# A change to a kernel

A Trainium2 kernel in raw Bass. Each change is traced through the code before it is run; then its result is given, and at the end why.

## The inputs

From the reference program:

~~~python
kernel_name = 'mk_recurrent_d2_jaxref_r8_3ecdf3'
~~~

The reference program's inputs, by name, type and shape:

~~~text
L0_attn_hidden_states: float32 [4, 512, 256]
L0_attn_in_proj_w: float32 [256, 8512]
L0_attn_conv_w: float32 [4352, 4]
L0_attn_conv_b: float32 [4352]
L0_attn_dt_bias: float32 [64]
L0_attn_A_log: float32 [64]
L0_attn_D_param: float32 [64]
L0_attn_norm_w: float32 [4096]
L0_attn_out_proj_w: float32 [4096, 256]
L0_ffn_w_gate_up: float32 [2048, 256]
L0_ffn_w_down: float32 [256, 1024]
L1_attn_Wqkv: float32 [256, 768]
L1_attn_bqkv: float32 [768]
L1_attn_Wo: float32 [256, 256]
L1_attn_bo: float32 [256]
L1_ffn_gate: float32 [256, 32]
L1_ffn_gate_up_proj: float32 [32, 256, 192]
L1_ffn_down_proj: float32 [32, 96, 256]
~~~

## The kernel

This version passes the check below. Parts that the changes do not touch are left out, as marked.

~~~python
import concourse.bass as bass
from concourse import mybir
from contextlib import ExitStack, contextmanager
F32 = mybir.dt.float32
F32R = mybir.dt.float32r
ALU = mybir.AluOpType
ACT = mybir.ActivationFunctionType
AX = mybir.AxisListType
P = 128
BATCH, SEQ, DM = 4, 512, 256
T = BATCH * SEQ
NT = T // P
KT = DM // P
CPB = SEQ // P
HEADS, HD, NS = 64, 64, 128
DI = HEADS * HD
PAIRS = HEADS // 2
DUOS = PAIRS // 2
UNITS = 2 * BATCH
EPS = 1e-5
EXPERTS, TOPK, FW = 32, 4, 96
# ... lines 22 to 28 left out
def phase_semaphores(nc, tag):
    taken = []
    def sem(name):
        taken.append(nc.alloc_semaphore(f"{tag}_{name}"))
        return taken[-1]
    yield sem
    nc.clear_and_free_semaphores(taken)
    nc.all_engine_barrier()
def split_matmuls(pe, out, w_hi, w_lo, x_hi, x_lo, seeded=False, more=False):
    n = len(w_hi)
    part = seeded or more
    for k in range(n):
        pe.matmul(out, w_hi[k], x_hi[k], start=(k == 0 and not seeded), stop=False, skip_group_check=part)
# ... lines 42 to 141 stand in the diff
                q, s = divmod(j - lag, UNITS)
# ... lines 143 to 148 stand in the diff
        slots(k)
    slots(DUOS - 1)
    slots(DUOS)
def even(stage):
    def even_units(k, j):
        if j % 2 == 0:
            stage(k, j)
    return even_units
def odd(stage):
    def odd_units(k, j):
# ... lines 159 to 165 stand in the diff
    STEPS, LAG, R = BATCH * MT, 2, 3
    CH, TILES, RAW, W = 512, 4, 4, 3 * P
    HT = T // 2
    with ExitStack() as ctx:
        sb = lambda n, s, d=F32: ctx.enter_context(nc.sbuf_tensor(f"ffn_{n}", s, d))
        sem = ctx.enter_context(phase_semaphores(nc, "ffn"))
        x = sb("x", [P, NT, DM])
        stats, mv = sb("stats", [P, NT, 6]), sb("mv", [P, NT, 2])
        veps, std, rstd, shift = (sb(n, [P, NT]) for n in ("veps", "std", "rstd", "shift"))
# ... lines 175 to 183 left out
        y, b_t = sb("y", [P, 2, SEQ]), sb("b_t", [P, SEQ])
# ... lines 185 to 187 left out
        last, last_b = sb("last", [P, NT // 2]), dt_t[:, :].rearrange("p (h c) -> p h c", h=HEADS)
# ... lines 189 to 192 left out
        side = [ctx.enter_context(nc.psum_tensor(f"ffn_side{i}", [P, SEQ], F32)) for i in range(2)]
# ... lines 194 to 202 left out
        x_in, raw_in = [sem(f"x_in{b}") for b in range(BATCH)], [sem(f"raw_in{i}") for i in range(RAW)]
        block = ctx.enter_context(nc.Block())
# ... lines 205 to 274 left out
        def _(pool):
            pool.memset(ident[:, :], 0.0).then_inc(const, 1)
            pool.memset(causal[:, :], 1.0).then_inc(const, 1)
            pool.wait_ge(const, 2)
            pool.affine_select(out=ident[:, :], in_=ident[:, :], compare_op=ALU.not_equal, fill=1.0, base=0,
                               pattern=[[-1, P]], channel_multiplier=1).then_inc(const, 1)
            pool.affine_select(out=causal[:, :], in_=causal[:, :], compare_op=ALU.is_ge, fill=0.0, base=0,
                               pattern=[[1, P]], channel_multiplier=-1).then_inc(const, 1)
            pool.memset(blank[:, :], 0.0).then_inc(blank_set, 1)
            pool.memset(keep[:, :], 1.0).then_inc(keep_done, 1)
            pool.wait_ge(keep_done, 1)
            pool.memset(chunks(keep[:, :])[:, :, 0:1], 0.0).then_inc(keep_done, 1)
        @block.tensor
        def _(pe):
            def turn(g):
                pe.wait_ge(xn_even, g + 1)
                pe.wait_ge(xn_odd, g + 1)
                wait(pe, lo_done, g - 1)
                for k in range(KT):
                    for t in range(2):
                        last = pe.transpose(side[g % 2][:, (2 * k + t) * P:(2 * k + t + 1) * P],
                                            x[:, 2 * g + t, k * P:(k + 1) * P], ident[:, :])
                last.then_inc(turned, 1)
# ... lines 298 to 341 left out
            def turn_b(b):
                pe.wait_ge(bc_ready, 2 * b + 2)
                pe.wait_ge(taps, 3 * (2 * b + 2))
                for c in range(CPB):
# ... lines 346 to 353 stand in the diff
                pe.wait_ge(ready, 1)
                for q in range(2):
# ... lines 356 to 379 left out
        def _(act):
# ... lines 381 to 383 left out
            def deviation(i, ts):
                act.wait_ge(veps_done, i + 1)
                act.activation(std[:, ts], veps[:, ts], ACT.Sqrt).then_inc(std_done, 1)
            def odd_tile(g):
                t = 2 * g + 1
                act.wait_ge(shift_done, 1 if g < 2 else 2)
                act.activation(x[:, t, :], x[:, t, :], ACT.Identity, bias=shift[:, t:t + 1], scale=rstd[:, t:t + 1])\
                   .then_inc(xn_odd, 1)
            def high(g):
                act.wait_ge(turned, g + 1)
                act.activation(xt_hi[:, :, g * 2 * P:(g + 1) * 2 * P], side[g % 2][:, :].rearrange("p (k t) -> p k t", k=KT),
                               ACT.Copy).then_inc(hi_done, 1)
# ... lines 396 to 409 left out
            def take_dt(b):
                rows = halves[b // 2][0]
                act.wait_ge(proj_dt, b + 1)
                if b == 0:
                    act.wait_ge(prm_in, 48)
                act.activation(v[rows, b % 2 * SEQ:(b % 2 + 1) * SEQ], side[b % 2][rows, :], ACT.Identity, bias=dp[rows, 0:1])\
                   .then_inc(v_ready, 1)
            def conv_first(b, s):
                act.wait_ge(proj, 2 * b + s + 1)
                wait(act, bc_ready, 2 * (b - 1) + s + 1 if b else 0)
                act.activation(y[:, s, :], side[s][:, :], ACT.Identity, bias=cp[:, s, 4:5], scale=cp[:, s, 3:4])\
                   .then_inc(conv0, 1)
            def conv_silu(b, s):
# ... lines 423 to 429 stand in the diff
                act.wait_ge(xn_even, NT // 2)
                act.wait_ge(turned, NT // 2)
                act.activation(av, v[:, :], ACT.Abs).then_inc(scal["abs"], 1)
                act.wait_ge(scal["abs"], 1)
                act.activation(av, av, ACT.Exp, scale=-1.0).then_inc(scal["exp"], 1)
# ... lines 435 to 497 left out
        def _(dve):
# ... lines 499 to 502 left out
            def statistics(i, b, e):
                ts = slice(b * CPB, e * CPB)
                for t in range(b * CPB, e * CPB):
                    if t % CPB == 0:
                        dve.wait_ge(x_in[t // CPB], 16)
                    dve.bn_stats(stats[:, t, :], x[:, t, :]).then_inc(stats_done, 1)
                dve.wait_ge(stats_done, CPB * (b + e))
                for t in range(b * CPB, e * CPB):
                    dve.bn_aggr(mv[:, t, :], stats[:, t, :]).then_inc(stats_done, 1)
                dve.wait_ge(stats_done, 2 * CPB * e)
                dve.tensor_scalar(veps[:, ts], mv[:, ts, 1], EPS, None, ALU.add).then_inc(veps_done, 1)
# ... lines 514 to 524 left out
            def low(g):
                dve.wait_ge(hi_done, g + 1)
                cols = slice(g * 2 * P, (g + 1) * 2 * P)
                dve.tensor_tensor(xt_lo[:, :, cols], side[g % 2][:, :].rearrange("p (k t) -> p k t", k=KT),
                                  xt_hi[:, :, cols].bitcast(F32), ALU.subtract).then_inc(lo_done, 1)
# ... lines 530 to 538 left out
            def conv_taps(b, s):
                dve.wait_ge(conv0, 2 * b + s + 1)
                for j in range(1, 4):
                    wait(dve, taps, 3 * (2 * b + s) + j - 1 if j > 1 else 0)
                    dve.scalar_tensor_tensor(y[:, s, j:SEQ], side[s][:, 0:SEQ - j], cp[:, s, 3 - j:4 - j], y[:, s, j:SEQ],
# ... lines 544 to 555 stand in the diff
                    dve.wait_ge(tr, 2 * f + q + 1)
                    for i in range(2):
                        src = side[q][:, :].rearrange("p (c i k e) -> p c i k e", c=CPB, i=2, e=2)[:, :, i, :, :]
# ... lines 559 to 620 left out
            for n in range(STEPS):
# ... lines 622 to 642 left out
                if n - 3 in CONV_AT:
                    take_b(CONV_AT[n - 3])
# ... lines 645 to 651 stand in the diff
        sem = ctx.enter_context(phase_semaphores(nc, "ssm"))
        pb = lambda n, s=(SEQ,): ctx.enter_context(nc.psum_tensor(f"ssm_{n}", [P, *s], F32))
        R = 4
        L = UNITS
# ... lines 656 to 658 left out
        prm = sb("prm", [P, L, 6])
# ... lines 660 to 666 stand in the diff
        xs = sb("xs", [P, R, SEQ])
        sg = sb("sg", [P, L, SEQ])
        xdt = sb("xdt", [P, R, SEQ])
        xw = sb("xw", [P, 2, SEQ - P])
        S = sb("S", [P, 2, CPB - 1, P])
        t1 = sb("t1", [P, 2, SEQ - P])
        t2 = sb("t2", [P, R, SEQ])
# ... lines 674 to 679 stand in the diff
                 "tr_done xdt_ready xw_ready d_ready exp_done m_ready yd_done st_done s1_done rec_done yo_done "
                 "t2_done t1_done hs_done h_ready sq_done acc_done out_done oacc_done "
                 "flags_done own_set zeroed relu_done wo_hi_done h_hi_done h_lo_done")
        (w_in, wo_in, w_hi_done, w_ready, wo_ready, x_ready, g_ready, conv0_done, taps_done, gate_done, xs_ready,
         tr_done, xdt_ready, xw_ready, d_ready, exp_done, m_ready, yd_done, st_done, s1_done, rec_done, yo_done,
         t2_done, t1_done, hs_done, h_ready, sq_done, acc_done, out_done, oacc_done,
# ... lines 686 to 697 stand in the diff
        @block.sync
        def _(sp):
            def weights(k, j):
                if j == 0 and not first(k):
                    wait(sp, w_ready, 2 * k - 2)
                    sp.dma_start(w_raw.rearrange("p e k n -> p e (k n)"),
                                 w_dram[bass.ds(2 * k, 2)].rearrange("e p n -> p e n")).then_inc(w_in, 16)
# ... lines 705 to 717 left out
            def cum_rows(k, j):
# ... lines 719 to 724 left out
                sp.dma_start(other[0:2, r, :, :].bitcast(F32), heads.rearrange("e s t -> s e t")).then_inc(other_in[r], 16)
                sp.dma_start(own[2:2 + 2 * CPB, r, :, :].bitcast(F32), heads.rearrange("e s (c t) -> (s c) e t", t=P))\
                  .then_inc(own_in[r], 16)
            def exp_cum(k, j):
                r, b, pair = j % R, j // 2, 2 * k + j % 2
                wait(sp, t1_done, N(k, j) - R)
                for i in range(2):
                    sp.dma_start(er[i * HD:(i + 1) * HD, r, :],
# ... lines 733 to 739 stand in the diff
                c = slice(s * P, (s + 1) * P)
                cols = slice(j // 2 * SEQ, (j // 2 + 1) * SEQ)
# ... lines 742 to 744 left out
                split_matmuls(pe, bank[:, :], [w_hi[:, j % 2, i, c] for i in range(KT)],
                              [w_lo[:, j % 2, i, c] for i in range(KT)], [xt_hi[:, i, cols] for i in range(KT)],
                              [xt_lo[:, i, cols] for i in range(KT)]).then_inc(done, 1)
# ... lines 748 to 766 left out
            def y_diag(k, j):
# ... lines 768 to 780 left out
            def states(k, j):
                n = N(k, j)
                pe.wait_ge(xw_ready, n)
# ... lines 784 to 798 stand in the diff
                n, e = N(k, j), j % 2
# ... lines 800 to 802 left out
                if e == 0:
                    wait(pe, oacc_done, BATCH * k + j // 2)
                for c in range(CPB):
                    cs = slice(c * P, (c + 1) * P)
# ... lines 807 to 814 stand in the diff
                if j < 2 and not first(k):
                    act.wait_ge(w_in, 16 * k)
                    act.wait_ge(g_ready, UNITS * k - 1 + j)
                    act.activation(w_hi[:, j, :, :], w_raw[:, j, :, :], ACT.Copy).then_inc(w_hi_done, 1)
# ... lines 819 to 825 stand in the diff
            def gate(k, j):
# ... lines 827 to 829 left out
                act.activation(sg[:, j, :], pg[:, :], ACT.Silu).then_inc(gate_done, 1)
            def conv_silu(k, j):
                n = N(k, j)
                act.wait_ge(taps_done, 3 * n)
                wait(act, t2_done, n - R)
                act.activation(xs[:, j % R, :], y[:, j % 2, :], ACT.Silu).then_inc(xs_ready, 1)
            def clamp(k, j):
                act.wait_ge(d_ready, N(k, j))
                act.activation(pd[:, :, :], pd[:, :, :], ACT.Relu).then_inc(relu_done, 1)
            def decay(k, j):
                act.wait_ge(relu_done, N(k, j))
                act.activation(pd[:, :, :], pd[:, :, :], ACT.Exp, scale=-1.0).then_inc(exp_done, 1)
            def first_state(k, j):
# ... lines 843 to 853 left out
            def h_high(k, j):
# ... lines 855 to 857 left out
                act.activation(h_hi[:, j % 2, :], h[:, j % R, :], ACT.Copy).then_inc(h_hi_done, 1)
            def squares(k, j):
                n = N(k, j)
# ... lines 861 to 868 stand in the diff
                if j < 2 and not first(k):
                    dve.wait_ge(w_hi_done, 2 * k + j - 1)
                    dve.tensor_tensor(w_lo[:, j, :, :], w_raw[:, j, :, :], w_hi[:, j, :, :].bitcast(F32), ALU.subtract)\
# ... lines 872 to 879 left out
            def conv_taps(k, j):
                n = N(k, j)
                dve.wait_ge(conv0_done, n)
                for i in range(1, 4):
                    if i > 1:
                        dve.wait_ge(taps_done, 3 * (n - 1) + i - 1)
                    dve.scalar_tensor_tensor(y[:, j % 2, i:SEQ], px[:, 0:SEQ - i], prm[:, j, 3 - i:4 - i],
                                             y[:, j % 2, i:SEQ], ALU.mult, ALU.add).then_inc(taps_done, 1)
# ... lines 888 to 894 stand in the diff
                                  pty[:, :].rearrange("p (n d) -> p n d", d=HD),
# ... lines 896 to 906 stand in the diff
                dve.wait_ge(yd_done, n)
# ... lines 908 to 923 left out
            def off_term(k, j):
                n = N(k, j)
                dve.wait_ge(yo_done, n)
                dve.wait_ge(er_in[j % R], 32 * (2 * k + j // R + 1))
                wait(dve, hs_done, n - 2)
                dve.tensor_tensor(t1[:, j % 2, :], ps[:, 0:SEQ - P], er[:, j % R, :], ALU.mult).then_inc(t1_done, 1)
            def add_out(k, j):
                if first(k) and j == 1:
                    dve.wait_ge(zeroed, 1)
                dve.wait_ge(out_done, N(k, j))
# ... lines 934 to 944 stand in the diff
                n = N(k, j)
# ... lines 946 to 967 left out
            def add_squares(k, j):
# ... lines 969 to 1042 stand in the diff
def attention_constants_phase(nc, ident_b, block_b, head_mask, later, ones, count, floor):
    with ExitStack() as ctx:
        sem = ctx.enter_context(phase_semaphores(nc, "ac"))
        s1, s2 = sem("ready"), sem("count")
        ci = ctx.enter_context(nc.sbuf_tensor("ac_ci", [P, CPB], mybir.dt.int32))
        block = ctx.enter_context(nc.Block())
        @block.gpsimd
        def _(pool):
# ... lines 1051 to 1069 left out
        def _(dve):
            dve.wait_ge(s2, 1)
            dve.tensor_copy(count[:, :], ci[:, :]).then_inc(s2, 1)
def attention_phase(nc, xt_hi, xt_lo, w_dram, b_dram, bv_dram, wo_dram, bo_dram, ident, s1_dram, meta, slot_i, xn_d, sorted_d):
    with ExitStack() as ctx:
        sb = lambda n, s, d=F32: ctx.enter_context(nc.sbuf_tensor(f"at_{n}", s, d))
        sem = ctx.enter_context(phase_semaphores(nc, "at"))
# ... lines 1077 to 1079 left out
        later, ones = sb("later", [P, P]), sb("ones", [P, P])
# ... lines 1081 to 1084 left out
        UNITS = HN * CPB
        w_raw = sb("w_raw", [P, KT, W])
        w_hi, w_lo = sb("w_hi", [P, KT, W], F32R), sb("w_lo", [P, KT, W], F32R)
        bias = sb("bias", [P, 2 * KT])
# ... lines 1089 to 1091 left out
        split = sb("split", [P, 4 * KT, SEQ], F32R)
# ... lines 1093 to 1112 left out
        pv = ctx.enter_context(nc.psum_tensor("at_pv", [P, SEQ], F32))
# ... lines 1114 to 1123 left out
        block = ctx.enter_context(nc.Block())
# ... lines 1125 to 1334 left out
            def high(b, m):
                act.wait_ge(full_done, b * 2 * KT + m + 1)
                act.activation((q_hi if m < KT else k_hi)[:, m % KT, :], full[:, m, :], ACT.Copy).then_inc(qk_hi_done, 1)
# ... lines 1338 to 1403 left out
            def low(b, m):
                dve.wait_ge(qk_hi_done, b * 2 * KT + m + 1)
                hi, lo = (q_hi, q_lo) if m < KT else (k_hi, k_lo)
                dve.tensor_tensor(lo[:, m % KT, :], full[:, m, :], hi[:, m % KT, :].bitcast(F32), ALU.subtract)\
                   .then_inc(qk_lo_done, 1)
# ... lines 1409 to 1488 left out
        sb = lambda n, s, d=F32: ctx.enter_context(nc.sbuf_tensor(f"ro_{n}", s, d))
        sem = ctx.enter_context(phase_semaphores(nc, "ro"))
# ... lines 1491 to 1500 left out
        tri, ones = sb("tri", [P, P], BF16), sb("ones", [P, P], BF16)
        one32, padded, ends = sb("one32", [P, EXPERTS]), sb("padded", [P, EXPERTS]), sb("ends", [P, EXPERTS])
# ... lines 1503 to 1512 left out
        w_in, w_hi_done, w_lo_done, product, taken, logits, step, exp_done, keep_done, sel_done, counted, const, stored = map(
            sem, "w_in w_hi_done w_lo_done product taken logits step exp_done keep_done sel_done counted const stored".split())
        block = ctx.enter_context(nc.Block())
        @block.sync
        def _(sp):
            sp.dma_start(wr[:, :, :], wg_dram.rearrange("(k p) n -> p k n", p=P)).then_inc(w_in, 16)
            sp.wait_ge(stored, 2)
            for z in range(2):
                sp.dma_start(expert_d[z], block_i[:, z:z + 1]).then_inc(stored, 16)
            sp.wait_ge(stored, 34)
# ... lines 1523 to 1563 left out
        def _(act):
            act.wait_ge(w_in, 16)
            act.activation(w_hi[:, :, :], wr[:, :, :], ACT.Copy).then_inc(w_hi_done, 1)
            for q in range(4):
                act.wait_ge(product, q + 1)
                act.activation(wt[:, q * SEQ:(q + 1) * SEQ], pw[q][0:EXPERTS, :], ACT.Copy).then_inc(taken, 1)
            act.wait_ge(step, 2)
            act.activation(l[:, :, :], l[:, :, :], ACT.Exp).then_inc(exp_done, 1)
# ... lines 1572 to 1634 left out
def experts_phase(nc, wg_dram, wu_dram, wd_dram, expert_d, rows_d, ident, y_d, x_dram, s_dram, out):
    with ExitStack() as ctx:
        sb = lambda n, s, d=F32: ctx.enter_context(nc.sbuf_tensor(f"moe_{n}", s, d))
        sem = ctx.enter_context(phase_semaphores(nc, "moe"))
# ... lines 1639 to 1641 left out
        RX, RY, EG = 3, 6, 4
        FG, RP = 2, 4
# ... lines 1644 to 1658 left out
        two = lambda n, s: [ctx.enter_context(nc.psum_tensor(f"moe_{n}{i}", s, F32)) for i in range(2)]
        px, ph, pt, py = two("px", [P, KT * P]), two("ph", [P, 2 * FW]), two("pt", [P, P]), two("py", [P, DM])
# ... lines 1661 to 1665 left out
        sent, planes_in = [sem(f"sent{i}") for i in range(RY)], [sem(f"planes_in{i}") for i in range(RP)]
        xs_in, out_sent = [sem(f"xs_in{i}") for i in range(FGROUPS)], [sem(f"out_sent{i}") for i in range(2)]
        block = ctx.enter_context(nc.Block())
# ... lines 1669 to 1820 left out
        def _(pool):
            pool.iota(sid_i[:, :], pattern=[[P, GROUPS * B]], base=1, channel_multiplier=1).then_inc(sid_done, 1)
            pool.wait_ge(sid_done, 1)
            pool.tensor_copy(sid[:, :], sid_i[:, :]).then_inc(sid_done, 1)
            for n in range(BLOCKS):
                g, i = divmod(n, B)
                pool.wait_ge(y_done, n + 1)
                pool.wait_ge(oid_done, g + 1)
                pool.indirect_dma_start(y_d, bass.IndirectOffsetOnAxis(oid[:, g % RX, i:i + 1], axis=0), y[:, n % RY, :], None,
                                        bounds_check=TOPK * T - 1, oob_is_err=False).then_inc(sent[n % RY], 16)
            for q in range(FGROUPS):
                pool.wait_ge(planes_in[q % RP], 64 * (q // RP + 1))
                pool.tensor_tensor(pl[:, q % RP, 2, :], pl[:, q % RP, 2, :], pl[:, q % RP, 3, :], ALU.add).then_inc(far_done, 1)
def recurrent_layers(nc, x, w_xg, w_bcdt, conv_bc, dt_prm, prm, w_out, f0_gate, f0_up, f0_down,
                     w_qkv, b_qk, b_v, w_o, b_o, w_router, f1_gate, f1_up, f1_down, out):
    dram = lambda n, s: nc.dram_tensor(n, s, F32).ap()
    scratch = (dram("cum_rows", [HEADS, BATCH, 2, SEQ]), dram("ecum", [HEADS, T]), dram("last", [HEADS, NT]),
               dram("tables", [P, PAIRS * BATCH * 3 * CPB * 2]))
    gate0, s1, x1, xn1 = (dram(n, [T, DM]) for n in ("gate0", "s1", "x1", "xn1"))
    sorted_d, planes = dram("sorted", [BLOCKS * P, ROW]), dram("planes", [TOPK * T, DM])
    expert_d = nc.dram_tensor("experts", [2, P, 1], mybir.dt.int32).ap()
    with ExitStack() as ctx:
        sb = lambda c, n, s, d=F32: c.enter_context(nc.sbuf_tensor(n, s, d))
        ident, causal = sb(ctx, "ident", [P, P]), sb(ctx, "causal", [P, P])
        feat = ctx.enter_context(ExitStack())
        xt_hi, xt_lo = sb(feat, "xt_hi", [P, KT, T], F32R), sb(feat, "xt_lo", [P, KT, T], F32R)
        with ExitStack() as mamba:
# ... lines 1848 to 1861 stand in the diff
        feat.close()
        experts_phase(nc, f1_gate, f1_up, f1_down, expert_d, sorted_d, ident, planes, x1, s1, out)
# ... lines 1864 to 1901 left out
~~~

## The check

Each version is built for the chip and then run in the instruction-level simulator with its race detector on. The run must end, and the outputs must be finite and agree with the reference within bounds. A version can fail by a data race, a semaphore race, a deadlock, NaN or inf, wrong values, a read of memory that it has not written, or a refusal by the build. The simulator fills memory that was never written with NaN and refuses most reads of bytes that still belong to an earlier tile.

## Change 1, to the kernel above

~~~diff
--- before.py
+++ after.py
@@ -42,100 +42,10 @@
         pe.matmul(out, w_hi[k], x_lo[k], start=False, stop=False, skip_group_check=part)
         last = pe.matmul(out, w_lo[k], x_hi[k], start=False, stop=(k == n - 1 and not more), skip_group_check=part)
     return last
-def layernorm_phase(nc, tag, x_dram, ident, xt_hi, xt_lo, x=None, xn_dram=None):
-    G = 4
-    PAIRT = NT // 2
-    with ExitStack() as ctx:
-        sb = lambda n, s, d=F32: ctx.enter_context(nc.sbuf_tensor(f"{tag}_{n}", s, d))
-        sem = ctx.enter_context(phase_semaphores(nc, tag))
-        loads = x is None
-        if loads:
-            x = sb("x", [P, NT, DM])
-        xn = sb("xn", [P, NT, DM])
-        stats = sb("stats", [P, NT, 6])
-        mv = sb("mv", [P, NT, 2])
-        veps = sb("veps", [P, NT])
-        std = sb("std", [P, NT])
-        rstd = sb("rstd", [P, NT])
-        shift = sb("shift", [P, NT])
-        pt = ctx.enter_context(nc.psum_tensor(f"{tag}_pt", [P, 4, KT, 2 * P], F32))
-        x_in = [sem(f"x_in{g}") for g in range(NT // G)]
-        stats_done, veps_done, std_done = sem("stats_done"), sem("veps_done"), sem("std_done")
-        xn_odd_done = sem("xn_odd_done")
-        xn_done, transposed, hi_done, lo_done = sem("xn_done"), sem("transposed"), sem("hi_done"), sem("lo_done")
-        xn_out = sem("xn_out")
-        block = ctx.enter_context(nc.Block())
-        xv = x_dram.rearrange("(t p) d -> p t d", p=P) if loads else None
-        @block.sync
-        def _(sp):
-            for g in range(NT // G if loads else 0):
-                sp.dma_start(x[:, g * G:(g + 1) * G, :], xv[:, g * G:(g + 1) * G, :]).then_inc(x_in[g], 16)
-            if xn_dram is not None:
-                for g in range(NT // G):
-                    sp.wait_ge(xn_done, (g + 1) * G // 2)
-                    sp.wait_ge(xn_odd_done, (g + 1) * G // 2)
-                    sp.dma_start(xn_dram.rearrange("(t p) d -> p t d", p=P)[:, g * G:(g + 1) * G, :],
-                                 xn[:, g * G:(g + 1) * G, :]).then_inc(xn_out, 16)
-                sp.wait_ge(xn_out, 16 * NT // G)
-        @block.vector
-        def _(dve):
-            for t in range(NT):
-                if loads and t % G == 0:
-                    dve.wait_ge(x_in[t // G], 16)
-                dve.bn_stats(stats[:, t, :], x[:, t, :]).then_inc(stats_done, 1)
-            dve.wait_ge(stats_done, NT)
-            for t in range(NT):
-                dve.bn_aggr(mv[:, t, :], stats[:, t, :]).then_inc(stats_done, 1)
-            dve.wait_ge(stats_done, 2 * NT)
-            dve.tensor_scalar(veps[:, :], mv[:, :, 1], EPS, None, ALU.add).then_inc(veps_done, 1)
-            dve.wait_ge(std_done, 1)
-            dve.reciprocal(rstd[:, :], std[:, :]).then_inc(veps_done, 1)
-            dve.wait_ge(veps_done, 2)
-            dve.scalar_tensor_tensor(shift[:, :], mv[:, :, 0], -1.0, rstd[:, :], ALU.mult, ALU.mult).then_inc(veps_done, 1)
-            def low_part(g):
-                dve.wait_ge(hi_done, g + 1)
-                dve.tensor_tensor(xt_lo[:, :, g * 2 * P:(g + 1) * 2 * P], pt[:, g % 4, :, :],
-                                  xt_hi[:, :, g * 2 * P:(g + 1) * 2 * P].bitcast(F32),
-                                  ALU.subtract).then_inc(lo_done, 1)
-            for g in range(PAIRT):
-                dve.tensor_scalar(xn[:, 2 * g, :], x[:, 2 * g, :], mv[:, 2 * g, 0:1], rstd[:, 2 * g:2 * g + 1],
-                                  ALU.subtract, ALU.mult).then_inc(xn_done, 1)
-                if g:
-                    low_part(g - 1)
-            low_part(PAIRT - 1)
-        @block.tensor
-        def _(pe):
-            for g in range(PAIRT):
-                pe.wait_ge(xn_done, g + 1)
-                pe.wait_ge(xn_odd_done, g + 1)
-                if g >= 4:
-                    pe.wait_ge(lo_done, g - 3)
-                for k in range(KT):
-                    for t in range(2):
-                        last = pe.transpose(pt[:, g % 4, k, t * P:(t + 1) * P],
-                                            xn[:, 2 * g + t, k * P:(k + 1) * P], ident[:, :])
-                last.then_inc(transposed, 1)
-        @block.scalar
-        def _(act):
-            act.wait_ge(veps_done, 1)
-            act.activation(std[:, :], veps[:, :], ACT.Sqrt).then_inc(std_done, 1)
-            act.wait_ge(veps_done, 3)
-            def odd_tile(g):
-                t = 2 * g + 1
-                act.activation(xn[:, t, :], x[:, t, :], ACT.Identity, bias=shift[:, t:t + 1], scale=rstd[:, t:t + 1])\
-                   .then_inc(xn_odd_done, 1)
-            odd_tile(0)
-            odd_tile(1)
-            for g in range(PAIRT):
-                act.wait_ge(transposed, g + 1)
-                act.activation(xt_hi[:, :, g * 2 * P:(g + 1) * 2 * P], pt[:, g % 4, :, :],
-                               ACT.Copy).then_inc(hi_done, 1)
-                if g + 2 < PAIRT:
-                    odd_tile(g + 2)
 def wait(eng, sem, count):
     if not isinstance(count, int) or count > 0:
         eng.wait_ge(sem, count)
-def pipeline(eng, *stages):
+def pipeline(eng, *stages, ends={}):
     def slots(k):
         for j in range(UNITS):
             for stage, lag in stages:
@@ -143,6 +53,9 @@
                 duo = k + q
                 if not isinstance(k, int) or 0 <= duo < DUOS:
                     stage(duo, s)
+            if isinstance(k, int) and k == DUOS:
+                for task, b in ends.get(j, ()):
+                    task(b)
     slots(-1)
     slots(0)
     with eng.Fori(1, DUOS - 1) as k:
@@ -159,7 +72,7 @@
         if j % 2 == 1:
             stage(k, j)
     return odd_units
-def front_phase(nc, x_dram, wg_dram, wu_dram, wd_dram, w_bcdt, conv_bc, dt_prm, ident, causal, xt_hi, xt_lo, b_tok, c_t, cb_m,
+def front_phase(nc, x_dram, wg_dram, wu_dram, wd_dram, w_bcdt, conv_bc, dt_prm, ident, causal, xt_hi, xt_lo, dyn,
                 gate_out, scratch, early, blank, sorted_d, w_xg, first_w):
     rows_d, ecum_d, last_d, tab_d = scratch
     MT = INTER // P
@@ -346,8 +259,8 @@
                     last = pe.transpose(side[0][:, c * P:(c + 1) * P], b_t[:, c * P:(c + 1) * P], ident[:, :])
                 last.then_inc(cbd, 1)
                 for c in range(CPB):
-                    t = slice((b * CPB + c) * P, (b * CPB + c + 1) * P)
-                    last = pe.matmul(side[1][:, c * P:(c + 1) * P], b_t[:, c * P:(c + 1) * P], c_t[:, t], start=True, stop=True)
+                    t = slice(c * P, (c + 1) * P)
+                    last = pe.matmul(side[1][:, t], b_t[:, t], dyn[:, b, 1, t], start=True, stop=True)
                 last.then_inc(cbd, 1)
             def turn_field(f):
                 src, ready = ((dt_t, vec["dt"]), (v, scal["wst"]))[f]
@@ -423,7 +336,7 @@
                 act.wait_ge(taps, 3 * (2 * b + s + 1))
                 if s == 0:
                     wait(act, cbd, 2 * b)
-                act.activation(b_t[:, :] if s == 0 else c_t[:, b * SEQ:(b + 1) * SEQ], y[:, s, :], ACT.Silu).then_inc(bc_ready, 1)
+                act.activation(b_t[:, :] if s == 0 else dyn[:, b, 1, :], y[:, s, :], ACT.Silu).then_inc(bc_ready, 1)
             def rates():
                 act.activation(a_neg[:, :], dp[:, 1:2], ACT.Exp).then_inc(scal["rate"], 1)
                 act.wait_ge(v_ready, BATCH)
@@ -544,12 +457,12 @@
                                              ALU.mult, ALU.add).then_inc(taps, 1)
             def take_b(b):
                 dve.wait_ge(cbd, 2 * b + 1)
-                dve.tensor_copy(b_tok[:, b * CPB:(b + 1) * CPB, :], side[0][:, :].rearrange("p (c n) -> p c n", n=NS))\
+                dve.tensor_copy(dyn[:, b, 0, :], side[0][:, :])\
                    .then_inc(cbe, 1)
             def take_cb(b):
                 dve.wait_ge(cbd, 2 * b + 2)
                 dve.wait_ge(const, 4)
-                dve.tensor_tensor(cb_m[:, b * CPB:(b + 1) * CPB, :], side[1][:, :].rearrange("p (c n) -> p c n", n=P),
+                dve.tensor_tensor(dyn[:, b, 2, :].rearrange("p (c n) -> p c n", n=P), side[1][:, :].rearrange("p (c n) -> p c n", n=P),
                                   causal[:, :].unsqueeze(1).broadcast_to([P, CPB, P]), ALU.mult).then_inc(cbe, 1)
             def take_field(f):
                 for q in range(2):
@@ -645,7 +558,8 @@
                     take_cb(CONV_AT[n - 3])
                 if n in FIELD_AT:
                     take_field(FIELD_AT[n])
-def ssm_phase(nc, xt_hi, xt_lo, w_dram, wo_dram, prm_dram, ident, b_tok, c_t, cb_m, scratch, out_acc, sq_acc, early, first_w):
+def ssm_phase(nc, xt_hi, xt_lo, w_dram, wo_dram, prm_dram, ident, dyn, scratch, out_acc, sq_acc, early, first_w,
+              x_dram, gate_dram, x1_dram, xn_dram):
     rows_d, ecum_d, last_d, tab_d = scratch
     with ExitStack() as ctx:
         sb = lambda n, s, d=F32: ctx.enter_context(nc.sbuf_tensor(f"ssm_{n}", s, d))
@@ -660,7 +574,6 @@
         tab = sb("tab", [P, L, 3, CPB * 2])
         own = sb("own", [P, 2, 2, P], F32R)
         other = sb("other", [P, 2, 2, SEQ], F32R)
-        flags = sb("flags", [P, CPB, P])
         m_t = sb("m_t", [P, R, 2, SEQ])
         er = sb("er", [P, R, SEQ - P])
         y = sb("y", [P, 2, SEQ])
@@ -674,6 +587,7 @@
         h = t2
         h_hi, h_lo = sb("h_hi", [P, 2, SEQ], F32R), sb("h_lo", [P, 2, SEQ], F32R)
         sq = sb("sq", [P, 2, SEQ])
+        flags = sq[:, 0, :].rearrange("p (c t) -> p c t", c=CPB)
         px, pg, pty, ps = (pb(n) for n in ("px", "pg", "pty", "ps"))
         pd, po = pb("pd", (2, SEQ)), pb("po", (CPB * DM,))
         names = ("w_in wo_in w_hi_done w_ready wo_ready x_ready g_ready conv0_done taps_done gate_done xs_ready "
@@ -686,12 +600,23 @@
          flags_done, own_set, zeroed, relu_done, wo_hi_done, h_hi_done, h_lo_done) = map(sem, names.split())
         prm_in, tab_in = ([sem(f"{n}{b}") for b in range(L)] for n in ("prm_in", "tab_in"))
         er_in = [sem(f"er_in{b}") for b in range(R)]
+        ends = ("ones_done sums var_done dev_done rstd_done scaled added stats_done veps_done std_done lrstd_done shift_done "
+                "xn_even xn_odd turned hi_done lo_done sent")
+        (ones_done, sums, var_done, dev_done, rstd_done, scaled, added, stats_done, veps_done, std_done, lrstd_done, shift_done,
+         xn_even, xn_odd, turned, hi_done, lo_done, sent) = map(sem, ends.split())
+        g_in, x_in = ([sem(f"{n}{b}") for b in range(BATCH)] for n in ("g_in", "x_in"))
+        ones, stats, mv = sb("ones", [P, 1]), sb("stats", [P, NT, 6]), sb("mv", [P, NT, 2])
+        var, dev, rstd, veps, std, lrstd, shift = (sb(n, [P, NT]) for n in ("var", "dev", "rstd", "veps", "std", "lrstd", "shift"))
+        g, x = ([dyn[:, b, i:i + 2, :].rearrange("p i (t d) -> p (i t) d", d=DM) for b in range(BATCH)] for i in (0, 2))
+        tiles = lambda b: slice(b * CPB, (b + 1) * CPB)
+        of_batch = lambda dram, b: dram.rearrange("(b t p) d -> b p t d", b=BATCH, p=P)[b]
+        units_of = lambda b: UNITS * (DUOS - 1) + 2 * b + 2
         own_in, other_in = ([sem(f"{n}{b}") for b in range(2)] for n in ("own_in", "other_in"))
         block = ctx.enter_context(nc.Block())
         FLAGS = 1 + 2 + 4
         def N(k, j):
             return UNITS * k + j + 1
-        def turn(k, j):
+        def uses(k, j):
             return k + 1
         def first(k):
             return isinstance(k, int) and k == 0
@@ -733,7 +658,18 @@
                                  ecum_d[bass.ds(2 * pair + i, 1), b * SEQ + P:(b + 1) * SEQ].broadcast_to([HD, SEQ - P]))\
                       .then_inc(er_in[r], 16)
             pipeline(sp, (weights, -6), (out_weights, 0), (tables, 0), (cum_rows, 2), (exp_cum, 2))
+            for b in range(BATCH):
+                sp.wait_ge(yo_done, units_of(b))
+                sp.dma_start(g[b], of_batch(gate_dram, b)).then_inc(g_in[b], 16)
+                sp.dma_start(x[b], of_batch(x_dram, b)).then_inc(x_in[b], 16)
+            for b in range(BATCH):
+                sp.wait_ge(added, b + 1)
+                sp.dma_start(of_batch(x1_dram, b), x[b]).then_inc(sent, 16)
+                sp.wait_ge(xn_even, 2 * (b + 1))
+                sp.wait_ge(xn_odd, 2 * (b + 1))
+                sp.dma_start(of_batch(xn_dram, b), g[b]).then_inc(sent, 16)
             sp.wait_ge(early, 16)
+            sp.wait_ge(sent, 32 * BATCH)
         @block.tensor
         def _(pe):
             def project(k, j, s, bank, done, used, at):
@@ -784,15 +720,14 @@
                 wait(pe, t1_done, n - 1)
                 for c in range(CPB - 1):
                     t = slice(c * P, (c + 1) * P)
-                    last = pe.matmul(ps[:, t], b_tok[:, j // 2 * CPB + c, :], xw[:, j % 2, t], start=True, stop=True)
+                    last = pe.matmul(ps[:, t], dyn[:, j // 2, 0, t], xw[:, j % 2, t], start=True, stop=True)
                 last.then_inc(st_done, 1)
             def y_off(k, j):
                 n = N(k, j)
                 pe.wait_ge(rec_done, 2 * n)
                 pe.wait_ge(s1_done, n)
                 for c in range(1, CPB):
-                    t = (j // 2 * CPB + c) * P
-                    last = pe.matmul(ps[:, (c - 1) * P:c * P], S[:, j % 2, c - 1, :], c_t[:, t:t + P],
+                    last = pe.matmul(ps[:, (c - 1) * P:c * P], S[:, j % 2, c - 1, :], dyn[:, j // 2, 1, c * P:(c + 1) * P],
                                      start=True, stop=True)
                 last.then_inc(yo_done, 1)
             def project_out(k, j):
@@ -807,8 +742,31 @@
                     last = split_matmuls(pe, po[:, c * DM:(c + 1) * DM], [h_hi[:, e, cs]], [h_lo[:, e, cs]],
                                          [wo_hi[:, e, :]], [wo_lo[:, e, :]], seeded=(e == 1 or c % 2 == 1), more=(e == 0))
                 last.then_inc(out_done, 1)
+            def square_sums(b):
+                pe.wait_ge(acc_done, units_of(b))
+                wait(pe, var_done, b)
+                if b == 0:
+                    pe.wait_ge(ones_done, 1)
+                    pe.wait_ge(taps_done, 3 * UNITS * DUOS)
+                for c in range(CPB):
+                    last = pe.matmul(px[:, b * CPB + c:b * CPB + c + 1], sq_acc[:, b, c * P:(c + 1) * P], ones[:, :],
+                                     start=True, stop=True)
+                last.then_inc(sums, 1)
+            def turn(b):
+                for i in range(2):
+                    n = 2 * b + i
+                    pe.wait_ge(xn_even, n + 1)
+                    pe.wait_ge(xn_odd, n + 1)
+                    wait(pe, lo_done, n - 1)
+                    for k in range(KT):
+                        for t in range(2):
+                            last = pe.transpose(pd[:, i, (2 * k + t) * P:(2 * k + t + 1) * P],
+                                                g[b][:, 2 * i + t, k * P:(k + 1) * P], ident[:, :])
+                    last.then_inc(turned, 1)
             pipeline(pe, (project_x, 0), (y_off, 4), (project_gate, 0), (differences, 2), (states, 3), (transposes, 2),
-                     (project_out, 6), (y_diag, 3))
+                     (project_out, 6), (y_diag, 3),
+                     ends={1: [(square_sums, 0)], 3: [(square_sums, 1)], 4: [(square_sums, 2), (turn, 0)],
+                           7: [(turn, 1), (square_sums, 3), (turn, 2), (turn, 3)]})
         @block.scalar
         def _(act):
             def split_high(k, j):
@@ -819,7 +777,7 @@
             def conv_first(k, j):
                 n = N(k, j)
                 act.wait_ge(x_ready, n)
-                act.wait_ge(prm_in[j], 16 * turn(k, j))
+                act.wait_ge(prm_in[j], 16 * uses(k, j))
                 wait(act, xs_ready, n - 2)
                 act.activation(y[:, j % 2, :], px[:, :], ACT.Identity, bias=prm[:, j, 4:5], scale=prm[:, j, 3:4])\
                    .then_inc(conv0_done, 1)
@@ -861,8 +819,30 @@
                 act.wait_ge(h_ready, n)
                 wait(act, acc_done, n - 2)
                 act.activation(sq[:, j % 2, :], h[:, j % R, :], ACT.Square).then_inc(sq_done, 1)
+            def deviation(b):
+                act.wait_ge(var_done, b + 1)
+                act.activation(dev[:, tiles(b)], var[:, tiles(b)], ACT.Sqrt).then_inc(dev_done, 1)
+            def spread(b):
+                act.wait_ge(veps_done, b + 1)
+                act.activation(std[:, tiles(b)], veps[:, tiles(b)], ACT.Sqrt).then_inc(std_done, 1)
+            def odd_tiles(b):
+                act.wait_ge(shift_done, b + 1)
+                for i in (1, 3):
+                    t = b * CPB + i
+                    act.activation(g[b][:, i, :], x[b][:, i, :], ACT.Identity, bias=shift[:, t:t + 1], scale=lrstd[:, t:t + 1])\
+                       .then_inc(xn_odd, 1)
+            def high(b):
+                for i in range(2):
+                    n = 2 * b + i
+                    act.wait_ge(turned, n + 1)
+                    act.activation(xt_hi[:, :, n * 2 * P:(n + 1) * 2 * P], pd[:, i, :].rearrange("p (k t) -> p k t", k=KT),
+                                   ACT.Copy).then_inc(hi_done, 1)
             pipeline(act, (out_weights_high, 0), (even(conv_silu), 2), (odd(gate), 1), (split_high, -1), (conv_first, 0), (odd(conv_silu), 1),
-                     (squares, 5), (h_high, 5), (even(gate), 0), (clamp, 2), (first_state, 3), (decay, 2))
+                     (squares, 5), (h_high, 5), (even(gate), 0), (clamp, 2), (first_state, 3), (decay, 2),
+                     ends={2: [(deviation, 0)], 3: [(deviation, 1)],
+                           4: [(spread, 0), (odd_tiles, 0), (spread, 1), (deviation, 2), (odd_tiles, 1), (high, 0)],
+                           7: [(high, 1), (spread, 2), (deviation, 3), (odd_tiles, 2), (high, 2), (spread, 3), (odd_tiles, 3),
+                               (high, 3)]})
         @block.vector
         def _(dve):
             def split_low(k, j):
@@ -888,7 +868,7 @@
             def x_times_dt(k, j):
                 n = N(k, j)
                 dve.wait_ge(tr_done, n)
-                dve.wait_ge(tab_in[j], 16 * turn(k, j))
+                dve.wait_ge(tab_in[j], 16 * uses(k, j))
                 wait(dve, yd_done, n - R)
                 wait(dve, xw_ready, n - R)
                 dve.tensor_tensor(xdt[:, j % R, :].rearrange("p (n d) -> p n d", d=HD),
@@ -896,11 +876,10 @@
                                   tab[:, j, 0, :].unsqueeze(2).broadcast_to([P, 2 * CPB, HD]), ALU.mult)\
                    .then_inc(xdt_ready, 1)
             def scores(k, j):
-                c = j // 2 * CPB
                 dve.wait_ge(exp_done, N(k, j))
                 wait(dve, yd_done, N(k, j) - R)
                 dve.tensor_tensor(m_t[:, j % R, :, :], pd[:, :, :],
-                                  cb_m[:, c:c + CPB, :].rearrange("p c i -> p (c i)").unsqueeze(1).broadcast_to([P, 2, SEQ]),
+                                  dyn[:, j // 2, 2, :].unsqueeze(1).broadcast_to([P, 2, SEQ]),
                                   ALU.mult).then_inc(m_ready, 1)
             def direct_term(k, j):
                 n = N(k, j)
@@ -934,11 +913,60 @@
                 b = j // 2
                 acc = out_acc[:, b * CPB:(b + 1) * CPB, :].rearrange("p c d -> p (c d)")
                 dve.tensor_tensor(acc, po[:, :], acc, ALU.add).then_inc(oacc_done, 1)
+            def variance(b):
+                dve.wait_ge(sums, b + 1)
+                dve.tensor_scalar(var[:, tiles(b)], px[:, tiles(b)], 1.0 / DI, EPS, ALU.mult, ALU.add).then_inc(var_done, 1)
+            def scale_and_gate(b):
+                dve.wait_ge(dev_done, b + 1)
+                dve.reciprocal(rstd[:, tiles(b)], dev[:, tiles(b)]).then_inc(rstd_done, 1)
+                dve.wait_ge(rstd_done, b + 1)
+                dve.wait_ge(g_in[b], 16)
+                dve.wait_ge(oacc_done, BATCH * (DUOS - 1) + b + 1)
+                for i in range(CPB):
+                    t = b * CPB + i
+                    dve.scalar_tensor_tensor(g[b][:, i, :], out_acc[:, t, :], rstd[:, t:t + 1], g[b][:, i, :], ALU.mult, ALU.mult)\
+                       .then_inc(scaled, 1)
+            def add_input(b):
+                dve.wait_ge(x_in[b], 16)
+                dve.wait_ge(scaled, CPB * (b + 1))
+                dve.tensor_tensor(x[b], x[b], g[b], ALU.add).then_inc(added, 1)
+            def statistics(b):
+                dve.wait_ge(added, b + 1)
+                for i in range(CPB):
+                    dve.bn_stats(stats[:, b * CPB + i, :], x[b][:, i, :]).then_inc(stats_done, 1)
+                dve.wait_ge(stats_done, CPB * (2 * b + 1))
+                for i in range(CPB):
+                    dve.bn_aggr(mv[:, b * CPB + i, :], stats[:, b * CPB + i, :]).then_inc(stats_done, 1)
+                dve.wait_ge(stats_done, CPB * (2 * b + 2))
+                dve.tensor_scalar(veps[:, tiles(b)], mv[:, tiles(b), 1], EPS, None, ALU.add).then_inc(veps_done, 1)
+            def normalise(b):
+                dve.wait_ge(std_done, b + 1)
+                dve.reciprocal(lrstd[:, tiles(b)], std[:, tiles(b)]).then_inc(lrstd_done, 1)
+                dve.wait_ge(lrstd_done, b + 1)
+                dve.scalar_tensor_tensor(shift[:, tiles(b)], mv[:, tiles(b), 0], -1.0, lrstd[:, tiles(b)], ALU.mult, ALU.mult)\
+                   .then_inc(shift_done, 1)
+                for i in (0, 2):
+                    t = b * CPB + i
+                    dve.tensor_scalar(g[b][:, i, :], x[b][:, i, :], mv[:, t, 0:1], lrstd[:, t:t + 1], ALU.subtract, ALU.mult)\
+                       .then_inc(xn_even, 1)
+            def low(b):
+                for i in range(2):
+                    n = 2 * b + i
+                    dve.wait_ge(hi_done, n + 1)
+                    cols = slice(n * 2 * P, (n + 1) * 2 * P)
+                    dve.tensor_tensor(xt_lo[:, :, cols], pd[:, i, :].rearrange("p (k t) -> p k t", k=KT),
+                                      xt_hi[:, :, cols].bitcast(F32), ALU.subtract).then_inc(lo_done, 1)
+            dve.memset(ones[:, :], 1.0).then_inc(ones_done, 1)
             dve.memset(own[:, :, :, :].bitcast(F32), 0.0).then_inc(own_set, 1)
             dve.wait_ge(own_set, 1)
             dve.memset(own[0:2, :, :, :].bitcast(F32), -1.0).then_inc(own_set, 1)
             pipeline(dve, (split_low, -1), (off_term, 4), (out_weights_low, 0), (conv_taps, 0), (x_times_dt, 2), (recurrence, 3), (odd(add_out), 6),
-                     (direct_term, 3), (scores, 2))
+                     (direct_term, 3), (scores, 2),
+                     ends={1: [(variance, 0)], 2: [(scale_and_gate, 0)], 3: [(add_input, 0), (variance, 1)],
+                           4: [(statistics, 0), (scale_and_gate, 1), (add_input, 1), (normalise, 0), (statistics, 1), (variance, 2),
+                               (normalise, 1), (low, 0), (scale_and_gate, 2)],
+                           7: [(add_input, 2), (low, 1), (statistics, 2), (variance, 3), (scale_and_gate, 3), (normalise, 2),
+                               (add_input, 3), (statistics, 3), (low, 2), (normalise, 3), (low, 3)]})
         @block.gpsimd
         def _(pool):
             def x_to_state(k, j):
@@ -969,74 +997,20 @@
                 pool.wait_ge(sq_done, N(k, j))
                 wait(pool, acc_done, N(k, j) - 1)
                 pool.tensor_tensor(sq_acc[:, j // 2, :], sq_acc[:, j // 2, :], sq[:, j % 2, :], ALU.add).then_inc(acc_done, 1)
-            pool.memset(flags[:, :, :], 0.0).then_inc(flags_done, 1)
+            pool.memset(flags, 0.0).then_inc(flags_done, 1)
             for part in range(2):
                 pool.wait_ge(flags_done, 1 + part)
-                pool.affine_select(out=flags[:, :, :], in_=flags[:, :, :], compare_op=ALU.not_equal, fill=1.0,
+                pool.affine_select(out=flags, in_=flags, compare_op=ALU.not_equal, fill=1.0,
                                    base=-2 - part * CPB, pattern=[[-1, CPB], [0, P]], channel_multiplier=1)\
                     .then_inc(flags_done, 1)
             pool.wait_ge(flags_done, FLAGS - 4)
             for r in range(2):
                 for e in range(2):
-                    pool.tensor_copy(other[:, r, e, :], flags[:, :, :].rearrange("p c t -> p (c t)")).then_inc(flags_done, 1)
+                    pool.tensor_copy(other[:, r, e, :], flags.rearrange("p c t -> p (c t)")).then_inc(flags_done, 1)
             pool.memset(out_acc[:, :, :], 0.0).then_inc(zeroed, 1)
             pool.memset(sq_acc[:, :, :], 0.0).then_inc(zeroed, 1)
             pool.wait_ge(zeroed, 2)
             pipeline(pool, (x_to_state, 3), (add_squares, 7), (gated, 5), (add_terms, 4), (h_low, 5))
-def mamba_output_phase(nc, x_dram, gate_dram, out_acc, sq_acc, x, x1_dram):
-    with ExitStack() as ctx:
-        sb = lambda n, s, d=F32: ctx.enter_context(nc.sbuf_tensor(f"mo_{n}", s, d))
-        sem = ctx.enter_context(phase_semaphores(nc, "mo"))
-        g = sb("g", [P, NT, DM])
-        ones = sb("ones", [P, 1])
-        var = sb("var", [P, NT])
-        std = sb("std", [P, NT])
-        rstd = sb("rstd", [P, NT])
-        pv = ctx.enter_context(nc.psum_tensor("mo_pv", [P, NT], F32))
-        ones_done, sums, var_done, std_done = map(sem, "ones_done sums var_done std_done".split())
-        x_in, g_in = [sem(f"x_in{q}") for q in range(4)], [sem(f"g_in{q}") for q in range(4)]
-        rstd_done, scaled, added, stored = map(sem, "rstd_done scaled added stored".split())
-        block = ctx.enter_context(nc.Block())
-        @block.sync
-        def _(sp):
-            for q in range(4):
-                ts = slice(4 * q, 4 * q + 4)
-                sp.dma_start(g[:, ts, :], gate_dram.rearrange("(t p) d -> p t d", p=P)[:, ts, :]).then_inc(g_in[q], 16)
-                sp.dma_start(x[:, ts, :], x_dram.rearrange("(t p) d -> p t d", p=P)[:, ts, :]).then_inc(x_in[q], 16)
-            ov = x1_dram.rearrange("(t p) d -> p t d", p=P)
-            for q in range(4):
-                sp.wait_ge(added, 4 * (q + 1))
-                sp.dma_start(ov[:, 4 * q:4 * q + 4, :], x[:, 4 * q:4 * q + 4, :]).then_inc(stored, 16)
-            sp.wait_ge(stored, 64)
-        @block.tensor
-        def _(pe):
-            pe.wait_ge(ones_done, 1)
-            for t in range(NT):
-                m = pe.matmul(pv[:, t:t + 1], sq_acc[:, t // CPB, (t % CPB) * P:(t % CPB + 1) * P], ones[:, :],
-                              start=True, stop=True)
-            m.then_inc(sums, 1)
-        @block.scalar
-        def _(act):
-            act.wait_ge(var_done, 1)
-            act.activation(std[:, :], var[:, :], ACT.Sqrt).then_inc(std_done, 1)
-        @block.vector
-        def _(dve):
-            dve.memset(ones[:, :], 1.0).then_inc(ones_done, 1)
-            dve.wait_ge(sums, 1)
-            dve.tensor_scalar(var[:, :], pv[:, :], 1.0 / DI, EPS, ALU.mult, ALU.add).then_inc(var_done, 1)
-            dve.wait_ge(std_done, 1)
-            dve.reciprocal(rstd[:, :], std[:, :]).then_inc(rstd_done, 1)
-            dve.wait_ge(rstd_done, 1)
-            for q in range(4):
-                ts = range(4 * q, 4 * q + 4)
-                dve.wait_ge(g_in[q], 16)
-                for t in ts:
-                    dve.scalar_tensor_tensor(g[:, t, :], out_acc[:, t, :], rstd[:, t:t + 1], g[:, t, :], ALU.mult, ALU.mult)\
-                       .then_inc(scaled, 1)
-                dve.wait_ge(x_in[q], 16)
-                for t in ts:
-                    dve.wait_ge(scaled, t + 1)
-                    dve.tensor_tensor(x[:, t, :], x[:, t, :], g[:, t, :], ALU.add).then_inc(added, 1)
 HN, HW = 16, 16
 GROUP = 4
 MASK_SCORE = 10000.0
@@ -1848,14 +1822,12 @@
             early = mamba.enter_context(phase_semaphores(nc, "mamba"))("early")
             blank = sb(mamba, "blank", [P, ROW])
             first_w = [sb(mamba, f"first_{n}", [P, KT * 4 * P], d) for n, d in (("raw", F32), ("hi", F32R), ("lo", F32R))]
-            b_tok, c_t, cb_m = sb(mamba, "b_tok", [P, NT, NS]), sb(mamba, "c_t", [P, T]), sb(mamba, "cb_m", [P, NT, P])
-            front_phase(nc, x, f0_gate, f0_up, f0_down, w_bcdt, conv_bc, dt_prm, ident, causal, xt_hi, xt_lo, b_tok, c_t, cb_m,
+            dyn = sb(mamba, "dyn", [P, BATCH, 4, SEQ])
+            front_phase(nc, x, f0_gate, f0_up, f0_down, w_bcdt, conv_bc, dt_prm, ident, causal, xt_hi, xt_lo, dyn,
                         gate0, scratch, early, blank, sorted_d, w_xg, first_w)
             out_acc, sq_acc = sb(mamba, "out_acc", [P, NT, DM]), sb(mamba, "sq_acc", [P, BATCH, SEQ])
-            ssm_phase(nc, xt_hi, xt_lo, w_xg, w_out, prm, ident, b_tok, c_t, cb_m, scratch, out_acc, sq_acc, early, first_w)
-            x1_sb = sb(mamba, "x1_sb", [P, NT, DM])
-            mamba_output_phase(nc, x, gate0, out_acc, sq_acc, x1_sb, x1)
-            layernorm_phase(nc, "ln1", None, ident, xt_hi, xt_lo, x=x1_sb, xn_dram=xn1)
+            ssm_phase(nc, xt_hi, xt_lo, w_xg, w_out, prm, ident, dyn, scratch, out_acc, sq_acc, early, first_w,
+                      x, gate0, x1, xn1)
         meta, slot_i = sb(feat, "meta", [P, NT, 3 * TOPK]), sb(feat, "slot_i", [P, NT, TOPK], mybir.dt.int32)
         router_phase(nc, xt_hi, xt_lo, w_router, ident, meta, slot_i, expert_d)
         attention_phase(nc, xt_hi, xt_lo, w_qkv, b_qk, b_v, w_o, b_o, ident, s1, meta, slot_i, xn1, sorted_d)
~~~

### Trace

1. Hunks in order.
   - `layernorm_phase` is removed. `pipeline` gains `ends`, run per slot when k == DUOS.
   - Front phase: `b_tok`, `c_t`, `cb_m` become `dyn[:, b, 0..2, :]`.
   - `ssm_phase`: `flags` aliases `sq[:, 0, :]`. It adds 18 named semaphores, eight `g_in`/`x_in`, small tiles, and `g`/`x` as views of `dyn` planes 0-1 and 2-3. `turn` is renamed `uses`.
   - SP gets eight loads and eight stores. PE gets `square_sums` in `px` and `turn` in `pd`. ACT and DVE get the norm stages.
   - `mamba_output_phase` is removed. The caller allocates `dyn` [P, 4, 4, 512].

2. Layout. `dyn[:, b, i:i + 2, :]` is [P, 2, 512]. The rearrange to (i t), d=256 has strides 512 and 256 with two t each, so it is one run of 4 tiles, [P, 4, 256]. In front, `take_b` writes plane 0, `conv_silu` s=1 writes plane 1, and `take_cb` writes plane 2. `states`, `y_off` and `scores` read those same planes at `j // 2`. Old offset `(b*CPB + c)*P` equals plane offset `c*P`. Plane 3 is written by the x load before any read.

3. Do the loads overwrite live planes? `sp.wait_ge(yo_done, units_of(b))` gives 122, 124, 126, 128, i.e. `y_off(15, 2b+1)`. `states` (lag 3) precedes it on PE, and the Trainium skill's tensor engine page says matmuls complete in program order, so planes 0 and 1 are finished. Plane 2 is read by DVE `scores` (slot u+2). `y_off` waits `rec_done` 2n, whose producer `recurrence` sits on DVE at slot u+3. PE also issues `y_diag(u)` before `y_off(u)`, though its wait line is left out. DVE is strict FIFO, and the `rec_done` increment comes from a later DVE instruction. The x load is therefore behind the plane 2 reads.

4. `flags` over `sq[:, 0, :]`: 4*128 = 512 elements, which fits. Could ACT `squares(0, 0)` overwrite it while pool copies it to `other`? `squares` waits `h_ready` 1, from `gated` at lag 5. Before that come DMA rows into `other` and `differences`, which need the initialised `other`; pool's copies come before its whole pipeline. The deciding `flags_done` waits are left out, but the chain other → pd → m_t → yd → h passes through those copies.

5. PSUM. `px` becomes the sum target: `taps_done` 3*8*16 = 384 covers every conv read, ACT's read being behind it through `conv0_done`. `square_sums(b)` waits `var_done` b, so PE and DVE alternate on the bank. Each column is one start=True matmul; the cleared bits do not touch data. `pd` is last read by `scores(15, 7)` in slot 16, j=1. `turn(0)` needs `xn_even` 1, issued on DVE at end 4. For n=2, `wait(pe, lo_done, 1)` frees bank 0; for n=7, 6 frees bank 1. `high` then `low` are ordered by `hi_done`. Total banks 4+2+2 = 8.

6. Deadlock, ends 1 to 3. PE end 1 waits `acc_done` 122: pool `add_squares(15, 1)` runs in slot j=0. DVE end 1 takes `sums` 1; ACT end 2 takes `var_done` 1; DVE end 2 takes `dev_done` 1, `g_in[0]` and `oacc_done` 61 (`add_out` in slot 15, j=7). SP's own pipeline ends with `exp_cum(15, 7)` needing `t1_done` 124, reached in slot 15. PE end 3 wants 124: pool slot j=2.

7. End 4. PE: `acc_done` 126, pool slot j=4, whose `add_squares` is ahead of that slot's `gated`. DVE: statistics(0) gives veps 1; ACT spread(0) gives std 1; scale(1) needs dev 2 (ACT end 3) and oacc 62. Then normalise(0), shift 1, odd_tiles(0); statistics(1), veps 2, spread(1); variance(2), var 3, deviation(2); normalise(1), odd_tiles(1). `turn(0)` gives turned 1, 2, then `high(0)`, `low(0)`. scale(2) takes dev 3 and oacc 63, issued in slot 3. No cycle.

8. End 7. PE turn(1) has xn 3, 4 and lo 1, 2. ACT high(1), DVE low(1); statistics(2), spread(2); square_sums(3) at acc 128, variance(3), deviation(3), scale(3), normalise(2), odd_tiles(2), turn(2), high(2), low(2). Then spread(3) uses veps 4, issued before low(2); normalise(3), odd_tiles(3), turn(3) with lo 5, 6, high(3), low(3). Each waited value is produced earlier in its queue.

9. Same-engine reads on DVE: the Trainium skill says the drain does not protect them. `rstd_done`, `scaled` CPB*(b+1), `added`, `stats_done` 4(2b+1) then 4(2b+2), and `lrstd_done` all close them. ACT overwrites odd tiles of g after `shift_done`, which follows DVE's wait on `added`. Stores wait `added` and both xn counters.

10. `xt_hi` is rewritten after `turned`. The last `project` is in slot 15, earlier on PE, so those reads are complete. `sent` is awaited only at 128 = 8*16, and each load has its own semaphore, so no mixed increments arise.

11. Names: 12+6 unpacked names match the 18 in the string. The local `turn` in PE is why `uses` exists; both printed callers are changed. Other callers in left-out lines cannot be seen.

12. Space in SSM, bytes: shared 1024 + 32768 + 12288 + 32768 + 16384 + 8192 = 103424. SSM printed tiles are about 100288, with about 1000 new. That gives 204.7 K bytes plus `blank` and the `wo` tiles, whose lines are left out. If `wo` is three 2 KiB tiles and `blank` about 1 KiB, the sum is near 211900 against about 212800. It is tight, and the total cannot be formed exactly. Front grows by 8192, with its total left out too.

13. Legality: `var` reads one PSUM operand; `low` reads one PSUM and one SBUF. Pool touches only SBUF, and DMA only SBUF and DRAM.

14. No fault follows from the printed lines. The riskiest new access is the x load over plane 2, closed by `yo_done` behind `rec_done`; the main residual risk is SBUF space. The forecast is a pass.

Verdict before the run: it passes the check (chance of passing: 82 in 100).

### Result

The version passed the check. It also gave the right result on a Trainium2 chip.

## Why change 1 passed

A near version failed with a data race:

~~~text
PsumBankConflict: PSUM bank conflict (core 0): PE WRITE(ssm_px) and the earlier DVE READ(ssm_px) both use PSUM bank 0, partitions 0-31, and nothing orders them: the earlier instruction is DVE instruction #1735 and engine PE is only synchronized with DVE instructions through #1733.
[cut]
~~~

From that version to this one:

~~~diff
--- before.py
+++ after.py
@@ -745,4 +745,5 @@
             def square_sums(b):
                 pe.wait_ge(acc_done, units_of(b))
+                wait(pe, var_done, b)
                 if b == 0:
                     pe.wait_ge(ones_done, 1)
~~~

The easiest place to break was `px`, which now serves four rounds of PE writes and DVE reads in one bank. `square_sums(b)` writes columns `b * CPB` to `b * CPB + 3`; `variance(b)` reads them. The columns of two rounds never overlap, but the Trainium skill's PSUM page makes the hazard bank by quadrant, so round b must not write while `variance(b - 1)` reads.

`wait(pe, var_done, b)` is the guard. `variance` increments `var_done` once per batch, so the values 1, 2, 3 hold rounds 1, 2, 3 behind the preceding read. `wait` skips the zero of round 0, where `pe.wait_ge(taps_done, 3 * UNITS * DUOS)`, 384, covers the convolution taps.

The near version differs only by that missing line. `pe.wait_ge(acc_done, units_of(b))` follows Pool's additions and says nothing of `variance(b - 1)`. The message reports a PE write of `ssm_px` against DVE read #1735, with PE synchronised only through #1733. The one line that differs orders `square_sums(b)` behind `variance(b - 1)` and the report goes away with it, so that is the pair; the round is not named. The message calls it a bank conflict on bank 0, partitions 0-31, matching that rule.

The trace in hindsight. The forecast was right. Step 5 decided it: "`square_sums(b)` waits `var_done` b, so PE and DVE alternate on the bank" is exactly the line the near version lacks. Step 14 ranked the x load over plane 2 as riskier, though the printed part of the near run's message shows only the `px` hazard.

Step 3 (who increments `rec_done`), step 4 (the `flags_done` waits and the chain to `h_ready`) and step 12 (the sizes of `blank` and the `wo` tiles) rested on left-out lines or a guess. The pass settles the doubt about space and, for the checker, shows no race on plane 2 or on `flags` over `sq`.

To carry over. When a phase tail reuses one PSUM bank for successive rounds of matmul writes and VectorE reads, check that each round's first write waits for the previous round's read, even if the columns are disjoint; a semaphore from the engine that feeds the matmul does not give that order if, like `acc_done` here, it says nothing of that read.
